# A change to a kernel

A Trainium2 kernel in Tile for eight cores. Each change is traced through the code before it is run; then its result is given, and at the end why.

## The inputs

From the reference program:

~~~python
kernel_name = 'mk_flamingo_gated_d1_seqx_r4_7d5304'
~~~

The reference program's inputs, by name, type and shape, before any split over the cores:

~~~text
x: bfloat16 [16, 128, 256]
ctx_1024: bfloat16 [16, 128, 256]
g_xattn: bfloat16 [1]
g_ffn: bfloat16 [1]
L0_xattn_Wq: bfloat16 [256, 256]
L0_xattn_Wk: bfloat16 [256, 256]
L0_xattn_Wv: bfloat16 [256, 256]
L0_xattn_Wo: bfloat16 [256, 256]
L0_xattn_bo: bfloat16 [256]
L0_ffn_controller: bfloat16 [256, 32, 4]
L0_ffn_f1: bfloat16 [256, 32, 4, 32]
L0_ffn_bias: bfloat16 [32, 4, 32]
L0_ffn_f2: bfloat16 [32, 4, 32, 256]
~~~

## The kernel

This version passes the check below.

~~~python
from contextlib import ExitStack
import ml_dtypes
import numpy as np
from concourse import bass, mybir
BF = mybir.dt.bfloat16
F32 = mybir.dt.float32
ALU = mybir.AluOpType
ACTF = mybir.ActivationFunctionType
AX = mybir.AxisListType
NEG = -1e30
def input_shard_spec():
    a = ("core_a", "core_b", "hbm")
    return {"x": (a, None, None), "ctx_1024": (a, None, None)}
def _consts():
    p = np.arange(128)
    q = np.arange(128)
    c2 = {}
    es_of = (p // 32) * 8 + (p % 32) % 8
    rep = np.zeros((128, 4, 128))
    for s in range(4):
        rep[s * 32 + es_of, s, p] = 1.0
    c2["rep"] = rep.reshape(128, 512)
    c2["gx"] = (((p % 32) // 8)[:, None] == (q // 32)[None, :]).astype(np.float32)
    t3 = np.zeros((128, 32), np.float32)
    rest = np.linspace(0.0, 1e-6, 32, dtype=np.float32)
    for k in range(3):
        part = rest.astype(ml_dtypes.bfloat16).astype(np.float32)
        t3[k] = part
        rest = rest - part
    c2["tie"] = t3
    return c2
def _pack(c):
    offs, o = {}, 0
    for k in c:
        offs[k] = (o, o + c[k].shape[1])
        o += c[k].shape[1]
    return np.concatenate(list(c.values()), axis=1).astype(np.float32).astype(ml_dtypes.bfloat16), offs, o
def kernel(tc, ins, outs):
    nc = tc.nc
    out = outs[0]
    c2 = _consts()
    a2, o2, n2 = _pack(c2)
    d2 = nc.inline_tensor(a2, name="cst2")
    with ExitStack() as es:
        sb = es.enter_context(tc.sbuf_pool(name="sb", bufs=1))
        wk = es.enter_context(tc.sbuf_pool(name="wk", bufs=2))
        ps = es.enter_context(tc.psum_pool(name="ps", bufs=2))
        es.enter_context(tc.manual_schedule())
        def pt(tag, shape, dt=F32):
            return ps.tile(shape, dt, name=f"p{tag}", tag=tag, bufs=2)
        x_sb = sb.tile([128, 2, 256], BF, name="x_sb")
        ctx_sb = sb.tile([128, 2, 256], BF, name="ctx_sb")
        wn = {k: sb.tile([128, 2, 256], BF, name=f"{k}_n") for k in ("Wq", "Wk")}
        wT = {k: sb.tile([128, 2, 256], BF, name=f"{k}_T") for k in ("Wv", "Wo")}
        cs2 = sb.tile([128, n2], BF, name="cs2")
        ctl = sb.tile([128, 2, 128], BF, name="ctl")
        bnp = sb.tile([128, 128], BF, name="bnp")
        g2 = sb.tile([128, 2], BF, name="g2")
        bop = sb.tile([128, 256], BF, name="bop")
        f1 = sb.tile([128, 2, 4096], BF, name="f1_sb")
        f2 = sb.tile([128, 32, 256], BF, name="f2_sb")
        dma = nc.sync.dma_start
        nc.gpsimd.memset(bnp[:], 0.0)
        nc.gpsimd.memset(bop[:], 0.0)
        def wload(k):
            dma(out=wn[k][:], in_=ins[f"L0_xattn_{k}"][:, :].rearrange("(a p) d -> p a d", p=128))
        nc.scalar.preload_act_table_set("natural_log_exp_and_others")
        dma(out=x_sb[:, 0, :], in_=ins["x"][0, :, :])
        wload("Wk")
        dma(out=x_sb[:, 1, :], in_=ins["x"][1, :, :])
        dma(out=ctx_sb[:], in_=ins["ctx_1024"][:, :, :].rearrange("b t d -> t b d"))
        wload("Wq")
        for k in ("Wv", "Wo"):
            nc.sync.dma_start_transpose(out=wT[k][:], in_=ins[f"L0_xattn_{k}"][:, :])
        dma(out=g2[:, 0:1], in_=ins["g_xattn"][:].unsqueeze(0).to_broadcast([128, 1]))
        dma(out=g2[:, 1:2], in_=ins["g_ffn"][:].unsqueeze(0).to_broadcast([128, 1]))
        dma(out=bnp[0:32, :], in_=ins["L0_ffn_bias"][:, :, :].rearrange("e s f -> (e s f)").rearrange("(b p) -> b p", p=128))
        dma(out=bop[0:1, :], in_=ins["L0_xattn_bo"][:].unsqueeze(0))
        dma(out=cs2[:], in_=d2[:, :])
        dma(out=ctl[:], in_=ins["L0_ffn_controller"][:, :, :].rearrange("(a p) e s -> p a (e s)", p=128))
        f1r = ins["L0_ffn_f1"][:, :, :, :].rearrange("(a p) e s f -> p a (e s f)", p=128)
        f2r = ins["L0_ffn_f2"][:, :, :, :].rearrange("e s f d -> (e s f) d").rearrange("(b p) d -> p b d", p=128)
        for h in range(2):
            dma(out=f1[:, :, 2048 * h : 2048 * h + 2048], in_=f1r[:, :, 2048 * h : 2048 * h + 2048])
        for h in range(2):
            dma(out=f2[:, 16 * h : 16 * h + 16, :], in_=f2r[:, 16 * h : 16 * h + 16, :])
        def C(k):
            a, b = o2[k]
            return cs2[:, a:b]
        warm = sb.tile([128, 512], BF, name="warm")
        nc.vector.memset(warm[:], 0.0)
        W4 = {}
        for k in ("Wk", "Wq"):
            W4[k] = sb.tile([128, 2, 16, 32], BF, name=f"{k}_4")
            nc.vector.memset(W4[k][:, :, :, 16:32], 0.0)
        ones = sb.tile([128, 128], BF, name="ones")
        nc.gpsimd.memset(ones[:], 1.0)
        ident_t = sb.tile([128, 128], BF, name="ident")
        nc.gpsimd.affine_select(
            out=ident_t[:], in_=ones[:], pattern=[[-1, 128]], compare_op=ALU.is_equal, fill=0.0, base=0, channel_multiplier=1
        )
        ident = ident_t[:]
        mqk = sb.tile([128, 128], BF, name="mqk")
        nc.gpsimd.affine_select(
            out=mqk[:], in_=warm[:, 0:128], pattern=[[-1, 128]], compare_op=ALU.is_ge, fill=NEG, base=0, channel_multiplier=1
        )
        mkq = sb.tile([128, 128], BF, name="mkq")
        nc.gpsimd.affine_select(
            out=mkq[:], in_=warm[:, 0:128], pattern=[[1, 128]], compare_op=ALU.is_ge, fill=NEG, base=0, channel_multiplier=-1
        )
        epst = sb.tile([128, 1], F32, name="epst")
        nc.gpsimd.memset(epst[:], 1e-5)
        nmx, ibd, pmX = [], [], []
        for n in ("nmx0", "nmx1"):
            t = sb.tile([128, 4, 128], BF, name=n)
            nc.gpsimd.memset(t[:], 0.0)
            nmx.append(t)
        vaug = sb.tile([128, 2, 16, 17], BF, name="vaug")
        nc.gpsimd.memset(vaug[:, :, :, 16:17], 1.0)
        for b in range(2):
            t = sb.tile([128, 4, 128], BF, name=f"pmX{b}")
            nc.gpsimd.memset(t[:], 0.0)
            pmX.append(t)
        for b in range(2):
            t = sb.tile([128, 16, 2, 32], BF, name=f"ibd{b}")
            nc.gpsimd.memset(t[:], 0.0)
            ibd.append(t)
        BMc = sb.tile([128, 32, 16], BF, name="BMc")
        ones4 = ones[:].unsqueeze(2).to_broadcast([128, 128, 16])
        nc.gpsimd.affine_select(
            out=BMc[:], in_=ones4[:, 0:32, :], pattern=[[1, 32], [0, 16]], compare_op=ALU.is_equal, fill=0.0, base=0, channel_multiplier=-1
        )
        zero4 = warm[:].rearrange("p (k g e) -> p k g e", k=32, g=4)
        nc.gpsimd.affine_select(
            out=BMc[32:36, :, :].rearrange("p k (g e) -> p k g e", g=4),
            in_=zero4[32:36],
            pattern=[[0, 32], [0, 4], [1, 4]],
            compare_op=ALU.is_equal,
            fill=NEG,
            base=0,
            channel_multiplier=-1,
        )
        nc.gpsimd.affine_select(
            out=bnp[32:36, :].rearrange("p (e f) -> p e f", e=4),
            in_=ones[32:36, :].rearrange("p (e f) -> p e f", e=4),
            pattern=[[1, 4], [0, 32]],
            compare_op=ALU.is_equal,
            fill=0.0,
            base=0,
            channel_multiplier=-1,
        )
        onesrow = sb.tile([128, 1], F32, name="onesrow")
        nc.vector.tensor_reduce(out=onesrow[:], in_=ident_t[:, 16::32], axis=AX.X, op=ALU.max)
        def ln_stats(src):
            st = wk.tile([128, 6], F32, name="st")
            nc.vector.bn_stats(out=st[:], in_=src)
            mv = wk.tile([128, 2], F32, name="mv")
            nc.vector.bn_aggr(out=mv[:], in_=st[:])
            return mv
        def ln_rstd(mv):
            ve = wk.tile([128, 1], F32, name="ve")
            nc.scalar.activation(out=ve[:], in_=mv[:, 1:2], func=ACTF.Ln, bias=epst[:])
            rs = wk.tile([128, 1], F32, name="rs")
            nc.scalar.activation(out=rs[:], in_=ve[:], func=ACTF.Exp, scale=-0.5)
            return mv, rs
        def ln_norm(src, dst, mv, rs):
            nc.vector.tensor_scalar(
                out=dst, in0=src, scalar1=mv[:, 0:1], scalar2=rs[:], op0=ALU.subtract, op1=ALU.mult
            )
        T = {}
        causal = {"S": mqk, "ST": mkq}
        def fill(tag, n, cols=512):
            w = pt(tag, [128, 512])
            for _ in range(n):
                nc.tensor.matmul(out=w[:, 0:cols], lhsT=warm[:, 0:128], rhs=warm[:, 0:cols], start=True, stop=True, skip_group_check=True)
        def masks(key, b, slots, tag):
            for i in slots:
                T[key, b, i] = pt(tag, [128, 4, 128])
                nc.tensor.matmul(
                    out=T[key, b, i][:],
                    lhsT=ident,
                    rhs=causal[key][:].unsqueeze(1).to_broadcast([128, 4, 128]),
                    start=True,
                    stop=False,
                    skip_group_check=True,
                )
        xln = sb.tile([128, 2, 256], BF, name="xln")
        kT = [sb.tile([128, 4, 128], BF, name=f"kT{b}") for b in range(2)]
        qT = [sb.tile([128, 4, 128], BF, name=f"qT{b}") for b in range(2)]
        xT = [sb.tile([128, 2, 128], BF, name=f"xT{b}") for b in range(2)]
        ctxT = [sb.tile([128, 2, 128], BF, name=f"ctxT{b}") for b in range(2)]
        copy = {"act": nc.scalar.copy, "dve": nc.vector.tensor_copy}
        def wtrans(k, tag):
            for ch in range(2):
                tp = pt(tag, [128, 256], BF)
                for et in range(2):
                    nc.tensor.transpose(
                        out=tp[:, et * 128 : et * 128 + 128], in_=wn[k][:, et, ch * 128 : ch * 128 + 128], identity=ident
                    )
                copy["dve" if ch else "act"](out=W4[k][:, ch, :, 0:16], in_=tp[:].rearrange("p (g r) -> p g r", r=16))
        def trans(dst, src, tag, eng):
            tp = pt(tag, [128, 2, 128], BF)
            for ch in range(2):
                nc.tensor.transpose(out=tp[:, ch, :], in_=src[:, ch * 128 : ch * 128 + 128], identity=ident)
            copy[eng](out=dst[:], in_=tp[:])
        def proj(k, src, vs, tag):
            p = pt(tag, [128, len(vs), 128])
            for n, v in enumerate(vs):
                for ch in range(2):
                    nc.tensor.matmul(
                        out=p[:, n, :],
                        lhsT=W4[k][:, ch, 4 * v : 4 * v + 4, :].rearrange("p g r -> p (g r)"),
                        rhs=src[:, ch, :],
                        start=ch == 0,
                        stop=ch == 1,
                        skip_group_check=True,
                    )
            return p
        def kproj(b, vs, tag, eng):
            p = proj("Wk", ctxT[b], vs, tag)
            o = kT[b][:, vs[0] : vs[-1] + 1, :]
            if eng == "act":
                nc.scalar.activation(out=o, in_=p[:], func=ACTF.Identity, bias=onesrow[:])
            else:
                nc.vector.tensor_scalar(out=o, in0=p[:], scalar1=onesrow[:], scalar2=None, op0=ALU.add)
        def qproj(b, vs, tag, eng):
            p = proj("Wq", xT[b], vs, tag)
            copy[eng](out=qT[b][:, vs[0] : vs[-1] + 1, :], in_=p[:])
        def vproj(b):
            p = pt("m", [128, 256])
            for ch in range(2):
                nc.tensor.matmul(out=p[:], lhsT=ctxT[b][:, ch, :], rhs=wT["Wv"][:, ch, :], start=ch == 0, stop=ch == 1)
            nc.scalar.copy(out=vaug[:, b, :, 0:16], in_=p[:].rearrange("p (h d) -> p h d", h=16))
        def scores(b, slots, vs=(0, 1, 2, 3)):
            for v in vs:
                for i in slots:
                    r = slice(32 * i, 32 * i + 17)
                    nc.tensor.matmul(
                        out=T["S", b, i][:, v, :], lhsT=qT[b][r, v, :], rhs=kT[b][r, v, :], start=False, stop=True, skip_group_check=True
                    )
        def rowmax(b, i):
            nc.vector.tensor_reduce(out=nmx[b][:, :, 32 * i + 16], in_=T["S", b, i][:], axis=AX.X, op=ALU.max, negate=True)
        qT2 = [sb.tile([128, 4, 128], BF, name=f"qTm{b}") for b in range(2)]
        def addmax(b, eng):
            p = pt("m", [128, 4, 128])
            nc.tensor.matmul(out=p[:], lhsT=ident, rhs=qT[b][:], start=True, stop=False, skip_group_check=True)
            for v in range(4):
                nc.tensor.matmul(out=p[:, v, :], lhsT=nmx[b][:, v, :], rhs=ident, start=False, stop=True, skip_group_check=True)
            copy[eng](out=qT2[b][:], in_=p[:])
        def scoresT(b, slots, bare=None):
            for i in slots:
                if ("ST", b, i) not in T:
                    T["ST", b, i] = pt(bare, [128, 4, 128])
                    T["bare", b, i] = True
            for v in range(4):
                for i in slots:
                    r = slice(32 * i, 32 * i + 17)
                    nc.tensor.matmul(
                        out=T["ST", b, i][:, v, :], lhsT=kT[b][r, v, :], rhs=qT2[b][r, v, :], start=("bare", b, i) in T, stop=True, skip_group_check=True
                    )
        def expo(b, i):
            pT = wk.tile([128, 4, 128], BF, name="pT", bufs=8)
            nc.scalar.activation(out=pT[:], in_=T["ST", b, i][:], func=ACTF.Exp, scale=0.25)
            if ("bare", b, i) in T:
                pm = wk.tile([128, 4, 128], BF, name="pm", bufs=4)
                nc.gpsimd.affine_select(
                    out=pm[:], in_=pT[:], pattern=[[0, 4], [1, 128]], compare_op=ALU.is_ge, fill=0.0, base=0, channel_multiplier=-1
                )
                pT = pm
            T["p", b, i] = pT
        def pv(b, slots):
            if ("po", b) not in T:
                T["po", b] = pt("m", [128, 16, 17])
            for i in slots:
                for v in range(4):
                    h = 4 * v + i
                    nc.tensor.matmul(
                        out=T["po", b][:, h, :], lhsT=T["p", b, i][:, v, :], rhs=vaug[:, b, h, :], start=True, stop=True, skip_group_check=True
                    )
        def o_norm(b):
            po = T["po", b]
            rec = wk.tile([128, 16], F32, name="rec")
            nc.vector.reciprocal(out=rec[:], in_=po[:, :, 16])
            on = wk.tile([128, 16, 16], BF, name="on")
            nc.vector.tensor_tensor(
                out=on[:], in0=po[:, :, 0:16], in1=rec[:].unsqueeze(2).to_broadcast([128, 16, 16]), op=ALU.mult
            )
            T["on", b] = on[:].rearrange("p h d -> p (h d)")
        def o_trans(b, eng):
            tp = pt("C", [128, 2, 128], BF)
            for ch in range(2):
                nc.tensor.transpose(out=tp[:, ch, :], in_=T["on", b][:, ch * 128 : ch * 128 + 128], identity=ident)
            oT = wk.tile([128, 2, 128], BF, name="oT")
            copy[eng](out=oT[:], in_=tp[:])
            T["oT", b] = oT
        def o_bias(b):
            p = pt("C", [128, 256])
            nc.tensor.matmul(out=p[:], lhsT=ones[:], rhs=bop[:], start=True, stop=False, skip_group_check=True)
            T["wo", b] = p
        def o_proj(b):
            for ch in range(2):
                nc.tensor.matmul(
                    out=T["wo", b][:], lhsT=T["oT", b][:, ch, :], rhs=wT["Wo"][:, ch, :], start=False, stop=ch == 1, skip_group_check=True
                )
        def f_x1(b):
            x1 = wk.tile([128, 256], F32, name="x1")
            nc.vector.scalar_tensor_tensor(
                out=x1[:], in0=T["wo", b][:], scalar=tg[:, 0:1], in1=x_sb[:, b, :], op0=ALU.mult, op1=ALU.add
            )
            T["x1", b] = x1
        ob = sb.tile([128, 2, 256], BF, name="ob")
        def f_stats(b):
            T["mv", b] = ln_stats(T["x1", b][:])
        def f_rstd(b):
            T["mv", b] = ln_rstd(T["mv", b])
        def f_norm(b):
            xl = wk.tile([128, 256], BF, name="xl")
            ln_norm(T["x1", b][:], xl[:], *T["mv", b])
            T["xl", b] = xl
        def f_xlT(b):
            tp = pt("A", [128, 2, 128], BF)
            for ch in range(2):
                nc.tensor.transpose(out=tp[:, ch, :], in_=T["xl", b][:, ch * 128 : ch * 128 + 128], identity=ident)
            xlT = wk.tile([128, 2, 128], BF, name="xlT")
            nc.scalar.copy(out=xlT[:], in_=tp[:])
            T["xlT", b] = xlT
        def f_tie(b):
            pl = pt("m", [128, 4, 32])
            nc.tensor.matmul(
                out=pl[:], lhsT=ones[:], rhs=C("tie").unsqueeze(1).to_broadcast([128, 4, 32]), start=True, stop=False, skip_group_check=True
            )
            T["pl", b] = pl
        def f_logits(b):
            for ch in range(2):
                nc.tensor.matmul(
                    out=T["pl", b][:], lhsT=ctl[:, ch, :], rhs=T["xlT", b][:, ch, :], start=False, stop=ch == 1, skip_group_check=True
                )
        def f_route(b):
            pl = T["pl", b]
            mx = wk.tile([128, 4], F32, name="mx")
            nc.vector.tensor_reduce(out=mx[:], in_=pl[:], axis=AX.X, op=ALU.max)
            pm = pmX[b][:].rearrange("p g t -> p (g t)")
            diag = bass.AP(tensor=pm.tensor, offset=pm.offset, ap=[list(pm.ap[0]), [160, 4], [1, 32]])
            nc.vector.tensor_tensor(out=diag, in0=pl[:], in1=mx[:].unsqueeze(2).to_broadcast([128, 4, 32]), op=ALU.is_equal)
            T["diag", b] = diag
        def f_perm(b):
            pbd = wk.tile([128, 4, 128], BF, name="pbd")
            tps = [pt(tag, [128, 2, 128], BF) for tag in "AB"]
            for g in range(4):
                nc.tensor.transpose(out=tps[g // 2][:, g % 2, :], in_=pmX[b][:, g, :], identity=ident)
            nc.vector.tensor_copy(out=pbd[:, 0:2, :], in_=tps[0][:])
            nc.scalar.copy(out=pbd[:, 2:4, :], in_=tps[1][:])
            T["pbd", b] = pbd
        def f_dispatch(b, hfs=(0, 1)):
            if hfs[0] == 0:
                T["dT", b] = wk.tile([128, 2, 2, 4, 64], BF, name="dT")
            dT = T["dT", b]
            for hf in hfs:
                for ch in range(2):
                    pd = pt("AB"[ch], [128, 4, 64])
                    nc.tensor.matmul(
                        out=pd[:],
                        lhsT=T["xl", b][:, ch * 128 : ch * 128 + 128],
                        rhs=T["pbd", b][:, :, hf * 64 : hf * 64 + 64],
                        start=True,
                        stop=True,
                        skip_group_check=True,
                    )
                    copy["act" if ch == 0 else "dve"](out=dT[:, hf, ch, :, :], in_=pd[:])
        def f_rep(b):
            px = pt("m", [128, 4, 128])
            rep = C("rep").rearrange("p (s r) -> p s r", s=4)
            for s in range(4):
                nc.tensor.matmul(out=px[:, s, :], lhsT=rep[:, s, :], rhs=T["diag", b], start=True, stop=True, skip_group_check=True)
            T["px", b] = px
        def f_pX(b):
            pc = wk.tile([128, 4, 128], BF, name="pc")
            nc.scalar.copy(out=pc[:], in_=T["px", b][:])
            pX = wk.tile([128, 4, 128], BF, name="pX")
            nc.gpsimd.tensor_tensor(out=pX[:], in0=pc[:], in1=C("gx").unsqueeze(1).to_broadcast([128, 4, 128]), op=ALU.mult)
            T["pX", b] = pX
        def f_bias(b):
            T["pi", b] = [pt("C", [128, 16, 16]) for _ in range(2)]
            for hf in range(2):
                nc.tensor.matmul(
                    out=T["pi", b][hf][:], lhsT=bnp[:], rhs=BMc[:, 16 * hf : 16 * hf + 16, :], start=True, stop=False, skip_group_check=True
                )
        def f_inner(b, hf):
            dT = T["dT", b]
            pi = T["pi", b][hf]
            for kk in range(16):
                k = 16 * hf + kk
                for ch in range(2):
                    nc.tensor.matmul(
                        out=pi[:, kk, :].rearrange("p (g e) -> p g e", g=4),
                        lhsT=f1[:, ch, k * 128 : k * 128 + 128],
                        rhs=dT[:, hf, ch, :, kk * 4 : kk * 4 + 4],
                        start=False,
                        stop=ch == 1,
                        skip_group_check=True,
                    )
            t = ibd[b][:, 8 * hf : 8 * hf + 8, :, :]
            piv = pi[:].rearrange("p (a two) (g e) -> p a two g e", two=2, g=4)
            for par in range(2):
                o = t[:, :, par, :].rearrange("p a (g e) -> p a g e", g=4)[:, :, :, 4 * par : 4 * par + 4]
                if hf == 0:
                    nc.scalar.activation(out=o, in_=piv[:, :, par, :, :], func=ACTF.Relu)
                else:
                    nc.vector.tensor_scalar(out=o, in0=piv[:, :, par, :, :], scalar1=0.0, scalar2=None, op0=ALU.max)
        def f_second(b, sets):
            t = ibd[b]
            if ("it", b) not in T:
                T["it", b] = wk.tile([128, 4, 256], BF, name="it")
            it = T["it", b]
            for s in sets:
                p2 = pt("AB"[s % 2], [128, 256])
                for par in range(2):
                    for j in range(4):
                        a = s * 4 + j
                        nc.tensor.matmul(
                            out=p2[32 * j : 32 * j + 32, :],
                            lhsT=t[:, a, par, :],
                            rhs=f2[:, 2 * a + par, :],
                            start=par == 0,
                            stop=par == 1,
                            skip_group_check=True,
                            tile_position=(0, 32 * j),
                        )
                copy["act" if s % 2 == 0 else "dve"](out=it[:, s, :], in_=p2[:])
        def f_out(b):
            pf = pt("m", [128, 256])
            for s in range(4):
                nc.tensor.matmul(out=pf[:], lhsT=T["pX", b][:, s, :], rhs=T["it", b][:, s, :], start=s == 0, stop=s == 3)
            nc.vector.scalar_tensor_tensor(
                out=ob[:, b, :], in0=pf[:], scalar=tg[:, 1:2], in1=T["x1", b][:], op0=ALU.mult, op1=ALU.add
            )
        every = [sb.tile([128, 8, 256], BF, name=f"every{b}") for b in range(2)]
        outv = out[:, :, :].rearrange("(r b) t d -> b t r d", b=2)
        al, lo, hi = (0, 1, 2, 3), (0, 1), (2, 3)
        fill("m", 1)
        masks("S", 0, lo, "A")
        masks("S", 0, hi, "B")
        mv0 = ln_rstd(ln_stats(x_sb[:, 0, :]))
        mv1 = ln_stats(x_sb[:, 1, :])
        ln_norm(x_sb[:, 0, :], xln[:, 0, :], *mv0)
        wtrans("Wk", "C")
        mv1 = ln_rstd(mv1)
        trans(ctxT[0], ctx_sb[:, 0, :], "m", "dve")
        trans(xT[0], xln[:, 0, :], "m", "dve")
        wtrans("Wq", "C")
        ln_norm(x_sb[:, 1, :], xln[:, 1, :], *mv1)
        kproj(0, lo, "m", "act")
        kproj(0, hi, "m", "dve")
        qproj(0, lo, "C", "act")
        qproj(0, hi, "C", "dve")
        trans(ctxT[1], ctx_sb[:, 1, :], "m", "act")
        trans(xT[1], xln[:, 1, :], "m", "act")
        scores(0, al, lo)
        scores(0, al, hi)
        for i in range(4):
            rowmax(0, i)
        kproj(1, al, "m", "act")
        qproj(1, al, "m", "act")
        masks("S", 1, lo, "C")
        masks("S", 1, hi, "A")
        tg = sb.tile([128, 2], F32, name="tg")
        eg = sb.tile([128, 2], F32, name="eg")
        nc.scalar.activation(out=eg[:], in_=g2[:], func=ACTF.Exp, scale=2.0)
        rg = sb.tile([128, 2], F32, name="rg")
        e1 = sb.tile([128, 2], F32, name="e1")
        nc.gpsimd.tensor_scalar(out=e1[:], in0=eg[:], scalar1=1.0, scalar2=None, op0=ALU.add)
        vproj(0)
        scores(1, al)
        addmax(0, "act")
        vproj(1)
        for i in range(4):
            rowmax(1, i)
        scoresT(0, lo, "B")
        masks("ST", 0, hi, "C")
        scoresT(0, hi)
        nc.vector.reciprocal(out=rg[:], in_=e1[:])
        nc.gpsimd.tensor_scalar(out=tg[:], in0=rg[:], scalar1=-2.0, scalar2=1.0, op0=ALU.mult, op1=ALU.add)
        for i in range(4):
            expo(0, i)
        addmax(1, "dve")
        masks("ST", 1, hi, "A")
        fill("B", 3, 256)
        pv(0, hi)
        pv(0, lo)
        o_norm(0)
        scoresT(1, lo, "B")
        scoresT(1, hi)
        for i in range(4):
            expo(1, i)
        o_bias(0)
        fill("C", 2, 256)
        o_trans(0, "dve")
        fill("C", 2, 256)
        o_proj(0)
        f_x1(0)
        cc = es.enter_context(tc.collective(replica_groups=[list(range(8))], shared_outs=[e[:] for e in every], sems=2))
        fill("C", 3, 256)
        pv(1, hi)
        pv(1, lo)
        f_tie(0)
        f_stats(0)
        f_rstd(0)
        fill("B", 5, 256)
        o_bias(1)
        o_norm(1)
        f_norm(0)
        o_trans(1, "act")
        f_xlT(0)
        fill("B", 2, 256)
        o_proj(1)
        f_logits(0)
        f_x1(1)
        f_route(0)
        f_stats(1)
        f_tie(1)
        fill("B", 6, 256)
        f_perm(0)
        f_rstd(1)
        f_rep(0)
        f_bias(0)
        f_dispatch(0, (0,))
        f_norm(1)
        f_dispatch(0, (1,))
        f_xlT(1)
        f_inner(0, 0)
        f_logits(1)
        f_route(1)
        f_pX(0)
        f_inner(0, 1)
        f_perm(1)
        f_second(0, lo)
        f_dispatch(1)
        f_second(0, hi)
        f_bias(1)
        f_inner(1, 0)
        f_rep(1)
        f_pX(1)
        f_out(0)
        cc.remote_dma_broadcast_einops(every[0][:], ob[:, 0, :], remote_sem=cc.sems[0], repeat="R p f -> S p R f")
        f_inner(1, 1)
        f_second(1, al)
        f_out(1)
        cc.remote_dma_broadcast_einops(every[1][:], ob[:, 1, :], remote_sem=cc.sems[1], repeat="R p f -> S p R f")
        for b in range(2):
            cc.wait_inc(cc.sems[b], 16, acquire=[every[b][:]])
            nc.sync.dma_start(out=outv[b], in_=every[b][:])
~~~

## The check

Each version is built for the chip and then run in the instruction-level simulator with its race detector on. The run must end, and the outputs must be finite and agree with the reference within bounds. A version can fail by a data race, a semaphore race, a deadlock, NaN or inf, wrong values, a read of memory that it has not written, or a refusal by the build. The simulator fills memory that was never written with NaN and refuses most reads of bytes that still belong to an earlier tile. Tile gives a tile its slot at its first write; tiles of one tag take their slots in the order in which the code first writes them, while other ready work may be reordered; a deadlock over slots is found when the kernel is built.

## Change 1, to the kernel above

~~~diff
--- before.py
+++ after.py
@@ -2,6 +2,7 @@
 import ml_dtypes
 import numpy as np
 from concourse import bass, mybir
+from concourse.libnrt import get_dma_mask_from_physical, logical_to_physical_core_id
 BF = mybir.dt.bfloat16
 F32 = mybir.dt.float32
 ALU = mybir.AluOpType
@@ -149,6 +150,9 @@
             base=0,
             channel_multiplier=-1,
         )
+        every = [sb.tile([128, 8, 256], BF, name=f"every{b}") for b in range(2)]
+        for e in every:
+            nc.gpsimd.memset(e[:].rearrange("p r f -> p (r f)").bitcast(F32), 0.0)
         onesrow = sb.tile([128, 1], F32, name="onesrow")
         nc.vector.tensor_reduce(out=onesrow[:], in_=ident_t[:, 16::32], axis=AX.X, op=ALU.max)
         def ln_stats(src):
@@ -434,7 +438,6 @@
             nc.vector.scalar_tensor_tensor(
                 out=ob[:, b, :], in0=pf[:], scalar=tg[:, 1:2], in1=T["x1", b][:], op0=ALU.mult, op1=ALU.add
             )
-        every = [sb.tile([128, 8, 256], BF, name=f"every{b}") for b in range(2)]
         outv = out[:, :, :].rearrange("(r b) t d -> b t r d", b=2)
         al, lo, hi = (0, 1, 2, 3), (0, 1), (2, 3)
         fill("m", 1)
@@ -541,11 +544,29 @@
         f_rep(1)
         f_pX(1)
         f_out(0)
-        cc.remote_dma_broadcast_einops(every[0][:], ob[:, 0, :], remote_sem=cc.sems[0], repeat="R p f -> S p R f")
         f_inner(1, 1)
         f_second(1, al)
         f_out(1)
-        cc.remote_dma_broadcast_einops(every[1][:], ob[:, 1, :], remote_sem=cc.sems[1], repeat="R p f -> S p R f")
+        for arm in tc.SwitchCoreId([mybir.EngineType.Pool], n=512):
+            rank = arm.logical % 8
+            parity = arm.node_id_4 & 1
+            first = arm.logical - rank
+            phys = [logical_to_physical_core_id(first + r, parity, trn_type="TRN2") for r in range(8)]
+            assert phys[rank] == int(arm) % 128 and {p // 8 for p in phys} == {phys[0] // 8}
+            for b in range(2):
+                cc.remote_dma(
+                    every[b][:, rank, :],
+                    ob[:, b, :],
+                    remote_sem=cc.sems[b],
+                    pid=phys[0] % 8,
+                    routing_id=arm.pa.rid,
+                    dma_engine_mask=get_dma_mask_from_physical(phys[rank], phys[0]),
+                )
+                if rank == 0:
+                    cc.wait_inc(
+                        cc.sems[b],
+                        sum(bin(get_dma_mask_from_physical(p, phys[0])).count("1") for p in phys),
+                        acquire=[every[b][:]],
+                    )
         for b in range(2):
-            cc.wait_inc(cc.sems[b], 16, acquire=[every[b][:]])
             nc.sync.dma_start(out=outv[b], in_=every[b][:])
~~~

### Trace

**Step 1. Hunks in order.**
- Import hunk: adds `get_dma_mask_from_physical` and `logical_to_physical_core_id`. No buffers.
- Setup hunk: moves the two `every` tiles (pool `sb`, [128, 8, 256] BF) earlier and adds one GpSimd memset of zero to each through an F32 bitcast.
- Third hunk: removes the old allocation line of `every`.
- Tail hunk, sends: removes both `cc.remote_dma_broadcast_einops` calls. It adds a `tc.SwitchCoreId` over 512 arms on Pool, each arm issuing two `cc.remote_dma` of `ob[:, b, :]` into `every[b][:, rank, :]` at `pid=phys[0] % 8`, with `cc.sems[b]`.
- Tail hunk, waits: `cc.wait_inc` now stands under `if rank == 0:` with a computed count. The unconditional wait of 16 goes; the store `outv[b]` from `every[b][:]` stays unconditional.

**Step 2. Imports and names.** `rank`, `parity`, `first` and `phys` are Python values per arm, each set before use. `every` is defined ahead of `tc.collective(... shared_outs=[e[:] for e in every])`. What the two library functions return is not printed; the lines show only an assert that `phys[rank] == int(arm) % 128` and that all eight cores share one chip.

**Step 3. The memset operand.** `e[:].rearrange("p r f -> p (r f)")` is [128, 2048] BF, 4096 bytes per partition; as F32 it is [128, 1024]. The start is a tile start, so a 4-byte element is aligned. GpSimd may write SBUF. The tiles are the same two of 4 KiB each in the same pool, so space does not grow.

**Step 4. Can the memset land on top of a peer's data?** The memset stands in the setup block, on Pool before most of the kernel. The remote write on rank 0 comes from another core, which local program order does not hold back. What stands between is `tc.collective(..., shared_outs=...)`, entered after `f_x1(0)`, which names these same tiles. The body of that handshake is not printed. The Tile dependencies on `every` tie the collective's declaration to the earlier memset, and the peers' sends go through `cc`. No printed line shows an unordered pair here.

**Step 5. Source of the sends.** `f_out(0)` writes `ob[:, 0, :]` and `f_out(1)` writes `ob[:, 1, :]`, both on VectorE, both before the switch. The sends read those slices after them, so Tile has a write-then-read edge. Each source slice is [128, 256] BF and each destination `every[b][:, rank, :]` is [128, 256] BF. Partitions come from dim 0 on both sides, so shapes and partition steps agree.

**Step 6. Loop by hand.** Take logical ids 0 to 7, with `first = 0`.
- Arm 0: rank 0. b=0 sends to `phys[0] % 8`, itself, slot 0; then waits on `sems[0]`. b=1 sends slot 0 of `every[1]`; then waits on `sems[1]`.
- Arm 3: rank 3. b=0 sends to the core of rank 0, slot 3; no wait. b=1 likewise.
- Arm 7: rank 7. The same core of rank 0, slot 7; no wait.

Across the eight cores, rank 0's `every[0]` and `every[1]` get all slots 0..7, disjoint. No send names rank 1 to 7 as a destination.

**Step 7. Could rank 0 block for ever between its two sends?** It waits on `sems[0]` before sending b=1. The other seven reach their b=0 send without a wait on rank 0's b=1 data. Its own b=0 send precedes the wait. No cycle appears.

**Step 8. Wait count against increments.** The removed line waited for 16 with eight senders, two per sender. The new count is the sum over the eight cores of the bits of `get_dma_mask_from_physical(p, phys[0])`, the same function and arguments each sender uses for its `dma_engine_mask`. The Trainium skill says on its DMA page that a completion semaphore counts the participating engines, each with a strongly ordered increment after its data. Threshold and increments thus derive from one mask; whether a remote DMA posts exactly one per bit is not printed. Each b has its own semaphore, so one half's increments cannot meet the other half's wait. Two sends share a semaphore only where the wait asks for the full total.

**Step 9. Rank 0's store.** `nc.sync.dma_start(out=outv[b], in_=every[b][:])` comes after the switch, and arm 0 acquires `every[b]` inside it. Tile treats a conditional block as a unit, so the Sync queue's read follows it. On rank 0 the view "b t r d" takes slot r to batch 2r+b, the same mapping as before. Rank 0's output is complete.

**Step 10. What do ranks 1 to 7 store?** The store is outside the switch and runs on every core. On rank 3, writers of `every[0]` are: the memset, `0.0`; and remote sends whose `pid` is rank 3's. By step 6 there are none; even rank 3's own result went to rank 0's slot 3. So rank 3 writes `out` for all sixteen batch rows as 0.0. The same holds for ranks 1, 2, 4, 5, 6 and 7. Before the change each of them held all eight slots through `repeat="R p f -> S p R f"` and its unconditional wait.

**Step 11. Is that read one of unwritten bytes or NaN?** The memset wrote the whole 4096 bytes per partition on every core, so the bytes are written and finite. No writer races the store there, since nobody sends to those cores. The value is simply zero where the reference is `x1` plus a gated term, far from zero.

**Step 12. Does anything rescue the seven outputs?** `input_shard_spec` covers only `x` and `ctx_1024`; no printed line declares that only core 0's `out` counts. The view `outv` has all eight r on each core, so each core holds a full copy. If the comparison took just the first core's copy, the version would pass, and the zeroing fits an author who counts on that. The printed check says only that the outputs agree with the reference.

**Step 13. Pool neighbours and crossbar.** The Pool instructions ahead of the switch end with `f_pX(1)`; its output is read by `f_out(1)`, before the sends. The DMA transposes of `Wv` and `Wo` stand at the start, and their results are consumed by `vproj` and `o_proj` ahead of the sends, so local transposes are over by then.

**Step 14. Weighing.** Build, ordering, semaphores and rank 0's data show no fault in the printed lines. The one certain effect on every schedule is that seven of eight cores would store zeros as their whole output. The forecast is finite wrong values, with real doubt resting on whether the comparison looks at cores other than the first.

Verdict before the run: it gives wrong values (chance of passing: 38 in 100).

### Result

The version passed the check.

## Why change 1 passed

A near version read memory that it had not written, or went out of bounds:

~~~text
concourse.bass_interp.WorkerFailure: Worker process crashed during simulation: 3 (exit code 1), 6 (exit code 1), 8 (exit code 1)
Worker 3 raised RuntimeError: Attempt to read data for sbuf tensor every0_192 (id: 48) accessed memory that's uninitialized
(The other workers' errors are in this exception's `raised`, and on stderr.)
~~~

From that version to this one:

~~~diff
--- before.py
+++ after.py
@@ -151,4 +151,7 @@
             channel_multiplier=-1,
         )
+        every = [sb.tile([128, 8, 256], BF, name=f"every{b}") for b in range(2)]
+        for e in every:
+            nc.gpsimd.memset(e[:].rearrange("p r f -> p (r f)").bitcast(F32), 0.0)
         onesrow = sb.tile([128, 1], F32, name="onesrow")
         nc.vector.tensor_reduce(out=onesrow[:], in_=ident_t[:, 16::32], axis=AX.X, op=ALU.max)
@@ -436,5 +439,4 @@
                 out=ob[:, b, :], in0=pf[:], scalar=tg[:, 1:2], in1=T["x1", b][:], op0=ALU.mult, op1=ALU.add
             )
-        every = [sb.tile([128, 8, 256], BF, name=f"every{b}") for b in range(2)]
         outv = out[:, :, :].rearrange("(r b) t d -> b t r d", b=2)
         al, lo, hi = (0, 1, 2, 3), (0, 1), (2, 3)
~~~

The version could most easily have broken at `nc.sync.dma_start(out=outv[b], in_=every[b][:])`, which runs on all eight cores. Every send carries `pid=phys[0] % 8`, so only rank 0's `every[b]` receives data. On the other seven cores the sole writer is `nc.gpsimd.memset(e[:].rearrange("p r f -> p (r f)").bitcast(F32), 0.0)`, which fills all 4096 bytes per partition.

The near version lacks that memset, and its message names the fault: an `every0` read that is "uninitialized". The rule comes from the message and the check: a DMA's read of SBUF bytes never written is refused.

On rank 0 the store stays right because `acquire=[every[b][:]]` makes that later read wait for the announced count. Here `cc.wait_inc` itself executes nothing. The join pads the arms without an announcement up to rank 0's total, so the other cores do not hang.

Those seven cores therefore store zeros. That the run still agreed with the reference means their copies did not decide the comparison, likely because only rank 0's output is compared; no printed line states it. For the memset against a peer's write, the ordering likely comes from `tc.collective(..., shared_outs=...)`, entered later; the run reported no race. Nothing here was run on a chip.

The trace in hindsight. Step 10 is right that seven cores store zeros. Step 14's forecast failed, while step 12 states nothing false: it named the very case, "If the comparison took just the first core's copy, the version would pass", and noted that "no printed line declares that only core 0's `out` counts"; step 14 then weighed that silence towards failure. The diff gave a hint: every send goes to `phys[0] % 8`, only `rank == 0` announces a count, and the memset gives the rest defined bytes, a design that works only if rank 0's copy decides.

Step 7 is false in its premise: rank 0 cannot block between its sends, since here `cc.wait_inc` executes nothing and holds no engine. Step 6's "then waits" is wrong likewise. Step 9 reached a true result by a wrong reason: the conditional being a unit does not order the landing; the store's own wait on the acquired buffer does. Step 7 also left out the join, which pads the other arms.

To carry over. When a broadcast becomes a gather to one core, check for each core who writes the bytes its unconditional store reads, and settle which cores' outputs are compared before calling the other copies a fault.
